# A change to a kernel

A Trainium2 kernel in raw Bass. Each change is traced through the code before it is run; then its result is given, and at the end why.

## The inputs

From the reference program:

~~~python
kernel_name = 'mk_adaln_ffn_d1_seqx_r8_f2ea4c'
~~~

The reference program's inputs, by name, type and shape:

~~~text
x: float32 [32, 32, 256]
itok_B_0_6: int32 [32]
L0_cond_W: float32 [256, 256]
L0_cond_A: float32 [8, 16, 256]
L0_cond_Bm: float32 [8, 256, 16]
L0_cond_scalings: float32 [8]
L0_ffn_w_gate: float32 [8, 256]
L0_ffn_w1: float32 [8, 704, 256]
L0_ffn_w2: float32 [8, 256, 704]
L0_ffn_w3: float32 [8, 704, 256]
~~~

## The kernel

This version passes the check below. Parts that the changes do not touch are left out, as marked.

~~~python
from contextlib import ExitStack
import concourse.bass as bass
from concourse import mybir
P = 128
TOKENS = 1024
DIM = 256
KC = DIM // P
HALF = 512
HALVES = TOKENS // HALF
BATCH, SEQ = 32, 32
ADAPTERS, RANK = 8, 16
EXPERTS = 8
HIDDEN = 704
FULL = HIDDEN // P
TAIL = HIDDEN - FULL * P
TILES = TOKENS // P
PAIRS = EXPERTS // 2
TOP = 2
ITEM_COLS = 2 * KC * P
TAILS_AT = FULL * ITEM_COLS
DOWN_AT = TAILS_AT + KC * 2 * TAIL
W_COLS = DOWN_AT + FULL * DIM
STACK_AT = W_COLS
HI_COLS = W_COLS + DIM
SLOT_COLS = HI_COLS + W_COLS
RING = 4
RING_SHIFT = 2
PIECES = [slice(0, 2 * ITEM_COLS), slice(2 * ITEM_COLS, DOWN_AT), slice(DOWN_AT, W_COLS)]
RAW_LOADS = [16, 16, 48]
PK_A = 0
PK_W = PK_A + KC * P
# ... lines 32 to 38 stand in the diff
WIDTH = [4 * P, 4 * P, 3 * P]
UNITS = [2 * P, 2 * P, P + TAIL]
CHOICES = TOP * TILES
SELECTED = 1
# ... lines 43 to 54 stand in the diff
            0.0031588352285325527, 1.2130615711212158, 310.5437927246094, 39749.59375]
KEY_OFFSET = 8.0 * (1 - LUT_MIN / 2)
ROUND_SIGNED = 1.5 * 2.0 ** 23
ROUND_POSITIVE = 2.0 ** 23
# ... lines 59 to 65 left out
U32 = mybir.dt.uint32
AX_X = mybir.AxisListType.X
# ... lines 68 to 73 stand in the diff
        def ps(name):
            return ctx.enter_context(nc.psum_tensor(name, [P, HALF], F32))
        def sem(name):
            return ctx.enter_context(nc.semaphore(name))
        zeros = sb("zeros", [P, P], F32R)
        ident = sb("ident", [P, P])
        before = sb("before", [P, P], F16)
        ones = sb("ones", [P, P], F16)
        iota_r = sb("iota_r", [P, P, CHOICES], U16)
        iota_s = sb("iota_s", [P, SLOTS + 1, CHOICES], U16)
        token_id = sb("token_id", [P, CHOICES], F16)
        spare_row = sb("spare_row", [P, SLOTS + 1])
# ... lines 86 to 89 left out
        rs = sb("rs", [P, 4, TILES])
# ... lines 91 to 97 left out
        ends_i = sb("ends_i", [P, EXPERTS], I32)
# ... lines 99 to 110 left out
        src_i = sb("src_i", [P, SLOTS + 1], U32)
        dst_a = sb("dst_a", [P, SLOTS + 1])
        dst_b = sb("dst_b", [P, SLOTS + 1])
# ... lines 114 to 119 stand in the diff
        adapter_f = sb("adapter_f", [P, 1])
        adapter_mask = sb("adapter_mask", [P, BATCH])
        rows = sb("rows", [P, SLOTS, DIM])
# ... lines 123 to 128 left out
        tail_hi = [sb(f"tail_hi{i}", [P, DIM], F32R) for i in range(2)]
        raw = sb("raw", [P, HI_COLS])
        stage = rows[:, SLOTS - HI_COLS // DIM:, :].rearrange("p s d -> p (s d)")
        with ExitStack() as early:
            def sb_early(name, shape, dt=F32):
                return early.enter_context(nc.sbuf_tensor(name, shape, dt))
# ... lines 135 to 138 left out
            pk_hi = sb_early("pk_hi", [P, PK_G], F32R)
            pk_lo = sb_early("pk_lo", [P, PK_G], F32R)
# ... lines 141 to 155 stand in the diff
        xt = ps("xt")
# ... lines 157 to 162 stand in the diff
        zeros_ready = sem("zeros_ready")
        consts_ready = sem("consts_ready")
# ... lines 165 to 168 left out
        xa_done = sem("xa_done")
# ... lines 170 to 177 stand in the diff
        logits_made = sem("logits_made")
# ... lines 179 to 188 left out
        src_ready = sem("src_ready")
        dst_done = sem("dst_done")
        dst_ready = sem("dst_ready")
        slots_ready = sem("slots_ready")
# ... lines 193 to 198 stand in the diff
        whi_step = sem("whi_step")
        ring_free = sem("ring_free")
# ... lines 201 to 203 left out
        xs_lo_ready = sem("xs_lo_ready")
        gu_done = sem("gu_done")
        silu_done = sem("silu_done")
        hid_done = sem("hid_done")
        ht_done = sem("ht_done")
        h_hi_ready = sem("h_hi_ready")
        h_lo_ready = sem("h_lo_ready")
        down_done = sem("down_done")
        y_out = sem("y_out")
        scattered = sem("scattered")
        x_back_in = sem("x_back_in")
        y_in = [sem(f"y_in{i}") for i in range(TILES // 2)]
# ... lines 216 to 222 stand in the diff
            return slice(h * HALF, (h + 1) * HALF)
        def as_f32(ap):
            return ap.bitcast(F32)
        def ring_at(e):
            return ((e + RING_SHIFT) % RING) * SLOT_COLS
        def hi_part(e, cols):
            return w_all[:, ring_at(e) + cols.start:ring_at(e) + cols.stop]
        def lo_part(e, cols):
            return w_all[:, ring_at(e) + HI_COLS + cols.start:ring_at(e) + HI_COLS + cols.stop]
        def stack_part(e, half):
# ... lines 233 to 243 stand in the diff
        c_bank = [gu[t // 2][:, (t % 2) * DIM:(t % 2 + 1) * DIM] for t in range(TILES)]
# ... lines 245 to 248 left out
        src_at, occ_at, second_at = 128, 256, 256 + SLOTS + 1
        block = ctx.enter_context(nc.Block())
        @block.sync
        def _(sp):
            for kc in range(KC):
# ... lines 254 to 283 stand in the diff
            nc.gpsimd.memset(as_f32(g_both[:, :, :]), 0.0).then_inc(zeros_ready, 1)
            nc.gpsimd.memset(ident[:, :], 0.0).then_inc(pool_step, 1)
            nc.gpsimd.memset(before[:, :], 1.0).then_inc(pool_step, 1)
            nc.gpsimd.memset(lower[:, :, :], float(P)).then_inc(pool_step, 1)
            nc.gpsimd.iota(adapter_i[:, :], [[0, 1]], base=0, channel_multiplier=1)
            pool.wait_ge(pool_step, 3)
# ... lines 290 to 312 left out
            def gather(s):
                nc.gpsimd.indirect_dma_start(
                    out=rows[:, s, :], out_offset=None, in_=c_dram[:, :],
                    in_offset=bass.IndirectOffsetOnAxis(ap=src_i[:, s:s + 1], axis=0)).then_inc(rows_in[s], 16)
            def low(e, k):
# ... lines 318 to 361 stand in the diff
                    nc.gpsimd.tensor_copy(hi_part(e, cols), raw[:, cols]).then_inc(whi_step, 1)
                    pool.wait_ge(whi_step, steps)
# ... lines 364 to 403 stand in the diff
                act.wait_ge(c_out, b + 1)
# ... lines 405 to 407 left out
            copy(pk_hi[:, 0:PK_W], pack[:, 0:PK_W]).then_inc(pk_hi_ready, 1)
# ... lines 409 to 418 stand in the diff
            copy(xa_hi[0][:, :], xa[0][:, :]).then_inc(xa_hi_ready, 1)
            act.wait_ge(g_done, 1)
            act.wait_ge(zeros_ready, 2)
# ... lines 422 to 428 stand in the diff
                copy(logits[:, tok_of(h)], logits_at[h]).then_inc(logits_out, 1)
# ... lines 430 to 439 left out
            expert_tail_hi(1)
# ... lines 441 to 448 stand in the diff
                                         bank[:, :].rearrange("p (a k b) -> p a k b", k=2, b=P)[:, :, 0, :],
                                         ACT.Silu).then_inc(silu_done, 1)
                else:
                    nc.scalar.activation(sg[i % 2][:, 0:P], bank[:, 0:P], ACT.Silu)
                    nc.scalar.activation(sg[i % 2][:, P:P + TAIL], bank[:, 2 * P:2 * P + TAIL],
# ... lines 454 to 467 stand in the diff
                if i < ITEMS:
                    silu(i)
                if j == 1 and s + 1 < SLOTS:
# ... lines 471 to 485 stand in the diff
            def chain(ins):
                steps[0] += 1
                ins.then_inc(dve_step, 1)
                dve.wait_ge(dve_step, steps[0])
            def beside(ins):
                steps[0] += 1
                ins.then_inc(dve_step, 1)
# ... lines 493 to 532 left out
            def full(i):
                return rt[:, i, :]
            def by_tile(ap):
                return ap.rearrange("p (t e) -> p t e", e=EXPERTS)
# ... lines 537 to 555 left out
                                    ALU.is_ge).then_inc(picked_ready, 1)
# ... lines 557 to 564 stand in the diff
            chain(nc.vector.tensor_scalar(filled[:, :], filled[:, :], ROUND_POSITIVE, ROUND_POSITIVE,
# ... lines 566 to 597 left out
            nc.vector.tensor_copy(src_i[:, :], xt[:, src_at:src_at + SLOTS + 1]).then_inc(src_ready, 1)
            chain(nc.vector.tensor_scalar(slot_f[:, :], slot_f[:, :], 1.0, float(EXPERTS), ALU.add, ALU.min))
            chain(nc.vector.tensor_tensor(slot_w[:, :], slot_f[:, :], digits[:, :], ALU.mult))
# ... lines 601 to 613 stand in the diff
                return nc.vector.tensor_tensor(lo_part(e, cols), raw[:, cols], as_f32(hi_part(e, cols)), ALU.subtract)
            def expert_tail_lo(e):
                dve.wait_ge(whi_ready, 4 * e + 4)
                nc.vector.tensor_tensor(stack_part(e, 1), raw_tail(e, LOWER), as_f32(tail_hi[e % 2][LOWER, :]),
# ... lines 618 to 627 stand in the diff
                                        as_f32(xs_hi[s % 2][:, :]), ALU.subtract).then_inc(xs_lo_ready, 1)
# ... lines 629 to 636 stand in the diff
                                            bank[:, :].rearrange("p (a k b) -> p a k b", k=2, b=P)[:, :, 1, :],
                                            sg[i % 2][:, :].rearrange("p (a b) -> p a b", b=P),
                                            ALU.mult).then_inc(hid_done, 1)
                else:
                    nc.vector.tensor_tensor(hid[i % HBUFS][:, 0:P], bank[:, P:2 * P], sg[i % 2][:, 0:P], ALU.mult)
                    nc.vector.tensor_tensor(
# ... lines 643 to 645 left out
                        ALU.mult).then_inc(hid_done, 1)
            def hidden_lo(i):
                dve.wait_ge(h_hi_ready, i + 1)
# ... lines 649 to 662 stand in the diff
                                              full(poly).unsqueeze(1).broadcast_to([P, TOP, TILES * EXPERTS]),
# ... lines 664 to 671 left out
                chain(nc.vector.reciprocal(rs[:, total, :], weight_sum[:, :]))
# ... lines 673 to 679 stand in the diff
                if i < ITEMS:
# ... lines 681 to 683 left out
                if 1 <= i <= ITEMS:
# ... lines 685 to 706 stand in the diff
# ... lines 707 to 712 left out
            def adapters(h):
# ... lines 714 to 723 left out
                for kc in range(KC):
                    pe.wait_ge(x_lo_ready, kc + 1 if h == 0 else KC + 1)
# ... lines 726 to 749 stand in the diff
                last.then_inc(g_done, 1)
            def base(t):
# ... lines 752 to 773 left out
            def turn_logits(h):
                pe.wait_ge(logits_out, h + 1)
                for t in range(h * TILES // HALVES, (h + 1) * TILES // HALVES):
                    last = nc.tensor.transpose(turned_logits[:, 2 * EXPERTS * t:2 * EXPERTS * (t + 1)],
# ... lines 778 to 784 stand in the diff
# ... lines 785 to 824 left out
            last.then_inc(dst_done, 1)
            pe.wait_ge(c_out, TILES // 2)
            for _ in range(KEEP_WARM):
# ... lines 828 to 835 stand in the diff
            def moving(at, offset, count):
                cols = w_all[:, bass.ds(at + offset, count * 2 * P)]
                return cols.rearrange("p (a b) -> p a b", b=2 * P)[:, :, 0:P]
            def gate_up(i, at):
                s, j = step_of(i)
                if j == 0:
# ... lines 842 to 849 stand in the diff
                stay_hi, stay_lo = xs_hi[s % 2], xs_lo[s % 2]
                for kc in range(KC):
# ... lines 852 to 857 stand in the diff
                    last = nc.tensor.matmul(out, stay_lo[:, kc * P:(kc + 1) * P], moving(at, first + kc * P, n),
                                            start=False, stop=kc == KC - 1)
# ... lines 860 to 867 stand in the diff
                last.then_inc(ht_done, 1)
            def down(i, at):
                s, j = step_of(i)
                pe.wait_ge(h_lo_ready, i + 1)
                if i == 0:
                    pe.wait_ge(dst_ready, 1)
                elif j == 0:
                    pe.wait_ge(y_out, s)
                out = ya[:, 0:DIM]
                for q in range(2):
                    stay_hi = h_hi[i % HBUFS][:, q * P:(q + 1) * P]
                    stay_lo = h_lo[i % HBUFS][:, q * P:(q + 1) * P]
                    if j == 2 and q == 1:
                        w_stack = w_all[:, bass.ds(at + STACK_AT, DIM)]
                        nc.tensor.matmul(out, stay_hi, w_stack, start=False, stop=False)
                        last = nc.tensor.matmul(out, stay_lo, w_stack, start=False, stop=True)
                    else:
                        cols = DOWN_AT + (2 * j + q) * DIM
                        w_h = w_all[:, bass.ds(at + cols, DIM)]
                        w_l = w_all[:, bass.ds(at + HI_COLS + cols, DIM)]
                        nc.tensor.matmul(out, stay_hi, w_l, start=j == q == 0, stop=False)
                        nc.tensor.matmul(out, stay_hi, w_h, start=False, stop=False)
                        last = nc.tensor.matmul(out, stay_lo, w_h, start=False, stop=False)
                last.then_inc(down_done, 1)
            def load_words():
# ... lines 893 to 933 stand in the diff
    from concourse.bass_utils import run_bass_kernel_spmd
    def chunked(a):
        return a.reshape(KC, P, *a.shape[1:]).swapaxes(0, 1)
    x = np.asarray(inputs["x"]).reshape(TOKENS, DIM)
    scal = np.repeat(np.asarray(inputs["L0_cond_scalings"]), RANK).reshape(P, 1)
    pack = np.concatenate([
        chunked(np.asarray(inputs["L0_cond_A"]).reshape(ADAPTERS * RANK, DIM).T).reshape(P, KC * P),
# ... lines 941 to 947 stand in the diff
    full = np.stack([gate[:, :, :body], up[:, :, :body]])
    full = full.reshape(2, EXPERTS, KC, P, FULL, P).transpose(1, 3, 4, 0, 2, 5).reshape(EXPERTS, P, TAILS_AT)
# ... lines 950 to 969 left out
~~~

## The check

Each version is built for the chip and then run in the instruction-level simulator with its race detector on. The run must end, and the outputs must be finite and agree with the reference within bounds. A version can fail by a data race, a semaphore race, a deadlock, NaN or inf, wrong values, a read of memory that it has not written, or a refusal by the build. The simulator fills memory that was never written with NaN and refuses most reads of bytes that still belong to an earlier tile.

## Change 1, to the kernel above

~~~diff
--- before.py
+++ after.py
@@ -32,7 +32,9 @@
 PK_B = PK_W + KC * DIM
 PK_G = PK_B + DIM
 PK_S = PK_G + KC * EXPERTS
-PK_COLS = PK_S + 1
+PK_WT = PK_S + 1
+PK_BT = PK_WT + KC * DIM
+PK_COLS = PK_BT + KC * P
 SLOTS = (TOP * TOKENS + EXPERTS * (P - 1)) // P
 STEPS = 3
 ITEMS = SLOTS * STEPS
@@ -43,12 +45,17 @@
 GU_BANKS = 4
 HBUFS = 3
 WARM_UP = 11
+DIRECT = 3
+SENT = SLOTS - DIRECT
 KEEP_WARM = 16
 PER_WORD = 6
 WORDS = (SLOTS + 1) // PER_WORD
 BITS = 4
-GATHERED = [(0, 4), (4, 10), (10, 16), (16, SLOTS)]
+GATHERED = [(0, 4), (4, 6), (6, 10), (10, 14), (14, 18), (18, 21), (21, SLOTS), (SLOTS, SLOTS)]
+SCATTERED = {4: (0, 2), 5: (2, 5), 6: (5, 6), 7: (6, 7)}
+PACE = 44
 STAGED = 1
+STAGED_LOW = 3
 Q_IN = 128.0
 LUT_MIN = -128.0
 EXP_POLY = [1.2659316303564871e-11, 9.735014572243017e-09, 6.169693278934574e-06,
@@ -68,6 +75,7 @@
 def moe_kernel(nc, x_dram, pack_dram, idx_dram, w_dram, wtail_dram, comb_dram, out_dram):
     c_dram = nc.dram_tensor("cond_rows", (TOKENS, DIM), F32, kind="Internal").ap()
     y_dram = nc.dram_tensor("expert_rows", (TOP * TOKENS + SLOTS * P, DIM), F32, kind="Internal").ap()
+    share_dram = nc.dram_tensor("shares", (P * TOP * TILES, 1), F32, kind="Internal").ap()
     with ExitStack() as ctx:
         def sb(name, shape, dt=F32):
             return ctx.enter_context(nc.sbuf_tensor(name, shape, dt))
@@ -114,6 +122,9 @@
         dst_i = sb("dst_i", [P, SLOTS + 1], U32)
         weight = sb("weight", [P, CHOICES])
         weight_sum = sb("weight_sum", [P, TILES])
+        share_at = sb("share_at", [P, 3, DIRECT], U32)
+        share = sb("share", [P, DIRECT])
+        place = sb("place", [P, DIRECT])
         idx = sb("idx", [P, BATCH], I32)
         idx_f = sb("idx_f", [P, BATCH])
         adapter_i = sb("adapter_i", [P, 1], I32)
@@ -141,15 +152,25 @@
             xa = [sb_early(f"xa{i}", [P, HALF]) for i in range(HALVES)]
             xa_hi = [sb_early(f"xa_hi{i}", [P, HALF], F32R) for i in range(HALVES)]
             xa_lo = [sb_early(f"xa_lo{i}", [P, HALF], F32R) for i in range(HALVES)]
-            w_t = sb_early("w_t", [P, KC, KC, P])
-            b_t = sb_early("b_t", [P, KC, P])
             c_rows = sb_early("c_rows", [P, TILES, DIM])
             g_both = sb_early("g_both", [P, KC + 1, P], F32R)
             logits = sb_early("logits", [P, TOKENS])
+        with ExitStack() as under:
+            at_stack = ((STAGED_LOW + RING_SHIFT) % RING) * SLOT_COLS + STACK_AT
+            under.enter_context(nc.sbuf_tensor("under_raw_low", [P, at_stack], F32))
+            raw_low_tail = under.enter_context(nc.sbuf_tensor("raw_low_tail", [P, DIM], F32))
+            raw_low = under.enter_context(nc.sbuf_tensor("raw_low", [P, W_COLS], F32))
         w_all = sb("w_all", [P, RING * SLOT_COLS], F32R)
         y_back = rows[:, 0:TOP * TILES, :].rearrange("p (k t) d -> p k t d", k=TOP)
         x_back = raw[:, 0:KC * TOKENS].rearrange("p (c t) -> p c t", c=KC)
         out_sb = raw[:, KC * TOKENS:2 * KC * TOKENS].rearrange("p (c t) -> p c t", c=KC)
+        here = ((EXPERTS // 2 + RING_SHIFT) % RING) * SLOT_COLS
+        hot_out = w_all[:, here:here + DIRECT * TOKENS].rearrange("p (l t) -> p l t", l=DIRECT)
+        here += DIRECT * TOKENS
+        y_hi = w_all[:, here:here + DIRECT * DIM].rearrange("p (l d) -> p l d", l=DIRECT)
+        here += DIRECT * DIM
+        y_lo = w_all[:, here:here + DIRECT * DIM].rearrange("p (l d) -> p l d", l=DIRECT)
+        tokens = iota_r[:, 0:TOKENS // CHOICES, :].rearrange("p a b -> p (a b)")
         gu = [ps(f"gu{i}") for i in range(GU_BANKS)]
         ht = [ps(f"ht{i}") for i in range(2)]
         ya = ps("ya")
@@ -157,6 +178,7 @@
         x_in = [sem(f"x_in{i}") for i in range(3)]
         pack_a_in = sem("pack_a_in")
         pack_in = sem("pack_in")
+        pack_w_in = sem("pack_w_in")
         idx_in = sem("idx_in")
         raw_in = [sem(f"raw_in{k}") for k in range(len(PIECES))]
         pool_step = sem("pool_step")
@@ -170,8 +192,6 @@
         xa_masked = sem("xa_masked")
         xa_hi_ready = sem("xa_hi_ready")
         xa_lo_ready = sem("xa_lo_ready")
-        turned = sem("turned")
-        turned_out = sem("turned_out")
         g_done = sem("g_done")
         g_hi_ready = sem("g_hi_ready")
         g_lo_ready = sem("g_lo_ready")
@@ -193,6 +213,7 @@
         rows_in = [sem(f"rows_in{s}") for s in range(SLOTS)]
         whi_ready = sem("whi_ready")
         stage_in = [sem(f"stage_in{k}") for k in range(len(PIECES))]
+        raw_low_in = [sem(f"raw_low_in{k}") for k in range(len(PIECES))]
         raw_free = [sem(f"raw_free{k}") for k in range(len(PIECES))]
         w_split0 = sem("w_split0")
         w_ready = sem("w_ready")
@@ -216,7 +237,13 @@
         y1_scaled = sem("y1_scaled")
         mixed = sem("mixed")
         weight_ready = sem("weight_ready")
-        out_turned = sem("out_turned")
+        rows_zeroed = sem("rows_zeroed")
+        share_out = sem("share_out")
+        share_at_ready = sem("share_at_ready")
+        share_in = sem("share_in")
+        places_ready = sem("places_ready")
+        y_hi_ready = sem("y_hi_ready")
+        joined = sem("joined")
         out_ready = sem("out_ready")
         out_stored = sem("out_stored")
         def tok_of(h):
@@ -233,11 +260,13 @@
             at = ring_at(e) + STACK_AT
             return w_all[half * TAIL:(half + 1) * TAIL, at:at + DIM]
         def from_raw(e):
-            return stage if e == STAGED else raw
+            return stage if e == STAGED else raw_low if e == STAGED_LOW else raw
         def raw_tail(e, part=slice(0, P)):
-            return from_raw(e)[part, W_COLS:HI_COLS]
+            return raw_low_tail[part, :] if e == STAGED_LOW else from_raw(e)[part, W_COLS:HI_COLS]
+        def landed_of(e):
+            return stage_in if e == STAGED else raw_low_in if e == STAGED_LOW else raw_in
         def turn_of(e):
-            return e if e < STAGED else e - 1
+            return 0 if e in (STAGED, STAGED_LOW) else e - (e > STAGED) - (e > STAGED_LOW)
         LOWER = slice(TAIL, 2 * TAIL)
         def step_of(i):
             return i // STEPS, i % STEPS
@@ -254,30 +283,38 @@
                 sp.dma_start(x[:, kc, 0:HALF], x_dram[:, kc, 0:HALF]).then_inc(x_in[kc], 16)
             sp.dma_start(x[:, :, HALF:], x_dram[:, :, HALF:]).then_inc(x_in[2], 16)
             def raw_weights(e):
-                into, landed = (stage, stage_in) if e == STAGED else (raw, raw_in)
+                landed = landed_of(e)
                 for k, cols in enumerate(PIECES):
-                    if e != STAGED and turn_of(e):
+                    if turn_of(e):
                         sp.wait_ge(raw_free[k], turn_of(e))
-                    sp.dma_start(into[:, cols], w_dram[e, :, cols]).then_inc(landed[k], 16)
+                    sp.dma_start(from_raw(e)[:, cols], w_dram[e, :, cols]).then_inc(landed[k], 16)
                 for half in range(2):
                     sp.dma_start(raw_tail(e, slice(half * TAIL, (half + 1) * TAIL)),
                                  wtail_dram[e // 2, (e % 2) * TAIL:(e % 2 + 1) * TAIL, :]).then_inc(landed[2], 16)
-            for e in range(EXPERTS):
+            raw_weights(0)
+            raw_weights(1)
+            sp.wait_ge(rows_in[1], 16)
+            raw_weights(2)
+            raw_weights(STAGED_LOW)
+            sp.dma_start(y_dram[0:TOP * TOKENS, :].rearrange("(p r) (h d) -> p (r h) d", p=P, h=KC),
+                         as_f32(zeros[:, :]).unsqueeze(1).broadcast_to(
+                             [P, TOP * TILES * KC, P])).then_inc(rows_zeroed, 16)
+            for e in range(4, EXPERTS):
                 raw_weights(e)
             for k in range(len(PIECES)):
-                sp.wait_ge(raw_free[k], EXPERTS - 1)
+                sp.wait_ge(raw_free[k], EXPERTS - 2)
             sp.dma_start(x_back, x_dram[:, :, :]).then_inc(x_back_in, 16)
-            sp.wait_ge(scattered, 16 * SLOTS)
+            sp.wait_ge(scattered, 16 * SENT)
             back = y_dram[0:TOP * TOKENS, :].rearrange("(k t p) d -> k p t d", k=TOP, p=P)
             for b in range(TILES // 2):
                 for k in range(TOP):
                     sp.dma_start(y_back[:, k, 2 * b:2 * b + 2, :],
                                  back[k, :, 2 * b:2 * b + 2, :]).then_inc(y_in[b], 16)
-            for b in range(TILES // 2):
+            for b in range(KC * HALVES):
                 sp.wait_ge(out_ready, b + 1)
-                tok = slice(2 * b * P, (2 * b + 2) * P)
-                sp.dma_start(out_dram[:, :, tok], out_sb[:, :, tok]).then_inc(out_stored, 16)
-            sp.wait_ge(out_stored, 16 * (TILES // 2))
+                h, c = b // KC, b % KC
+                sp.dma_start(out_dram[:, c, tok_of(h)], out_sb[:, c, tok_of(h)]).then_inc(out_stored, 16)
+            sp.wait_ge(out_stored, 16 * KC * HALVES)
         @block.gpsimd
         def _(pool):
             nc.gpsimd.memset(as_f32(zeros[:, :]), 0.0).then_inc(zeros_ready, 1)
@@ -318,44 +355,58 @@
                 cols = PIECES[k]
                 return nc.gpsimd.tensor_tensor(lo_part(e, cols), from_raw(e)[:, cols], as_f32(hi_part(e, cols)),
                                                ALU.subtract)
-            def tail_low(e, gathered):
-                for s in range(*gathered):
+            def gathered_beside(e, k):
+                return range(GATHERED[e][0] + k, GATHERED[e][1], len(PIECES))
+            def tail_low(e):
+                recent = gathered_beside(e - 1, 2) if e > 1 else range(*GATHERED[0])
+                for s in [*recent, *gathered_beside(e, 0), *gathered_beside(e, 1)]:
                     pool.wait_ge(rows_in[s], 16)
+                if e in SCATTERED:
+                    pool.wait_ge(scattered, 16 * (SCATTERED[e][0] + min(2, SCATTERED[e][1] - SCATTERED[e][0])))
                 return nc.gpsimd.tensor_tensor(stack_part(e, 1), raw_tail(e, LOWER), as_f32(tail_hi[e % 2][LOWER, :]),
                                                ALU.subtract)
-            pool.wait_ge(whi_ready, 1)
-            low(0, 0).then_inc(w_split0, 1)
-            pool.wait_ge(w_split0, 1)
-            pool.sem_inc(raw_free[0], 1)
             pool.wait_ge(src_ready, 1)
             pool.wait_ge(c_stored, 16 * (TILES // 2))
             for s in range(*GATHERED[0]):
                 gather(s)
-            for e in (1, 2):
+            def scatter(s):
+                pool.wait_ge(dst_ready, 1)
+                pool.wait_ge(rows_zeroed, 16)
+                pool.wait_ge(y_out, s + 1)
+                nc.gpsimd.indirect_dma_start(
+                    out=y_dram[:, :], out_offset=bass.IndirectOffsetOnAxis(ap=dst_i[:, s:s + 1], axis=0),
+                    in_=rows[:, s, :], in_offset=None).then_inc(scattered, 16)
+            def beside_piece(e, k):
+                for s in gathered_beside(e, k):
+                    gather(s)
+                if e in SCATTERED and SCATTERED[e][0] + k < SCATTERED[e][1]:
+                    scatter(SCATTERED[e][0] + k)
+            pool.wait_ge(w_ready, 1)
+            for e in (1, 2, 3):
                 for k in range(len(PIECES)):
                     pool.wait_ge(whi_ready, 4 * e + k + 1)
                     ins = low(e, k)
                     if k == 2:
                         ins.then_inc(low_done, 1)
-                    elif e != STAGED:
+                    elif from_raw(e) is raw:
                         ins.then_inc(raw_free[k], 1)
+                    if k < 2:
+                        beside_piece(e, k)
                 pool.wait_ge(low_done, e)
                 pool.wait_ge(whi_ready, 4 * e + 4)
                 pool.wait_ge(w_ready, e)
-                tail_low(e, GATHERED[e - 1]).then_inc(w_ready, 1)
+                tail_low(e).then_inc(w_ready, 1)
                 pool.wait_ge(w_ready, e + 1)
-                if e != STAGED:
+                if from_raw(e) is raw:
                     pool.sem_inc(raw_free[2], 1)
-                for s in range(*GATHERED[e]):
-                    gather(s)
+                beside_piece(e, 2)
             steps = 0
-            for e in range(3, EXPERTS):
-                if e >= RING:
-                    pool.wait_ge(slots_ready, 1)
-                    last = nc.gpsimd.value_load(ends_i[0:1, e - RING:e - RING + 1], min_val=1, max_val=SLOTS)
-                    pool.wait_ge(down_done, last * STEPS)
-                    pool.sem_inc(ring_free, 1)
-                    pool.wait_ge(ring_free, e - RING + 1)
+            for e in range(RING, EXPERTS):
+                pool.wait_ge(slots_ready, 1)
+                last = nc.gpsimd.value_load(ends_i[0:1, e - RING:e - RING + 1], min_val=1, max_val=SLOTS)
+                pool.wait_ge(down_done, last * STEPS)
+                pool.sem_inc(ring_free, 1)
+                pool.wait_ge(ring_free, e - RING + 1)
                 for k, cols in enumerate(PIECES):
                     steps += 1
                     pool.wait_ge(raw_in[k], RAW_LOADS[k] * (turn_of(e) + 1))
@@ -364,40 +415,48 @@
                     ins = low(e, k)
                     if k < 2:
                         ins.then_inc(raw_free[k], 1)
+                        beside_piece(e, k)
                 steps += 2
                 nc.gpsimd.tensor_copy(tail_hi[e % 2][:, :], raw_tail(e)).then_inc(whi_step, 1)
                 nc.gpsimd.tensor_copy(stack_part(e, 0), raw_tail(e, slice(0, TAIL))).then_inc(whi_step, 1)
                 pool.wait_ge(whi_step, steps)
-                tail_low(e, GATHERED[e - 1] if e - 1 < len(GATHERED) else (0, 0)).then_inc(w_ready, 1)
+                tail_low(e).then_inc(w_ready, 1)
                 pool.wait_ge(w_ready, e + 1)
                 pool.sem_inc(raw_free[2], 1)
-                if e < len(GATHERED):
-                    for s in range(*GATHERED[e]):
-                        gather(s)
-            pool.wait_ge(dst_ready, 1)
-            for s in range(SLOTS):
-                pool.wait_ge(y_out, s + 1)
+                beside_piece(e, 2)
+            nc.gpsimd.iota(tokens, [[1, TOKENS]], base=0, channel_multiplier=0,
+                           allow_small_or_imprecise_dtypes=True).then_inc(pool_step, 1)
+            pool.wait_ge(share_at_ready, 1)
+            pool.wait_ge(share_out, 16)
+            for l in range(DIRECT):
                 nc.gpsimd.indirect_dma_start(
-                    out=y_dram[:, :], out_offset=bass.IndirectOffsetOnAxis(ap=dst_i[:, s:s + 1], axis=0),
-                    in_=rows[:, s, :], in_offset=None).then_inc(scattered, 16)
+                    out=share[:, l:l + 1], out_offset=None, in_=share_dram[:, :],
+                    in_offset=bass.IndirectOffsetOnAxis(ap=share_at[:, 2, l:l + 1], axis=0)).then_inc(share_in, 16)
+            for s in range(SCATTERED[EXPERTS - 1][1], SENT):
+                pool.wait_ge(hid_done, s + PACE)
+                scatter(s)
+            pool.wait_ge(pool_step, 4)
+            for l in range(DIRECT):
+                nc.gpsimd.tensor_scalar(hot_out[:, l, :], tokens, place[:, l:l + 1], None,
+                                        ALU.is_equal).then_inc(places_ready, 1)
         @block.scalar
         def _(act):
             act.dma_start(pack[:, 0:PK_W], pack_dram[:, 0:PK_W]).then_inc(pack_a_in, 16)
-            act.dma_start(pack[:, PK_W:], pack_dram[:, PK_W:]).then_inc(pack_in, 16)
+            act.dma_start(pack[:, PK_G:], pack_dram[:, PK_G:]).then_inc(pack_in, 16)
             act.dma_start(idx[:, :], idx_dram[:, :]).then_inc(idx_in, 16)
+            act.dma_start(pack[:, PK_W:PK_G], pack_dram[:, PK_W:PK_G]).then_inc(pack_w_in, 16)
             nc.scalar.preload_act_table(ACT.Silu)
             def copy(out, in_):
                 return nc.scalar.activation(out, in_, ACT.Copy)
             def expert_hi(e, k):
                 cols = PIECES[k]
-                act.wait_ge(stage_in[k] if e == STAGED else raw_in[k],
-                            RAW_LOADS[k] * (1 if e == STAGED else turn_of(e) + 1))
+                act.wait_ge(landed_of(e)[k], RAW_LOADS[k] * (turn_of(e) + 1))
                 copy(hi_part(e, cols), from_raw(e)[:, cols]).then_inc(whi_ready, 1)
             def expert_tail_hi(e):
                 copy(stack_part(e, 0), raw_tail(e, slice(0, TAIL)))
                 if e >= 2:
                     act.wait_ge(w_ready, e - 1)
-                copy(tail_hi[e % 2][:, :], raw_tail(e)).then_inc(whi_ready, 1)
+                copy(tail_hi[e % 2][LOWER, :], raw_tail(e, LOWER)).then_inc(whi_ready, 1)
             def c_copy(b):
                 act.wait_ge(c_done, b + 1)
                 copy(c_rows[:, 2 * b:2 * b + 2, :].rearrange("p t d -> p (t d)"), gu[b][:, :]).then_inc(c_out, 1)
@@ -409,10 +468,6 @@
             for kc in range(KC):
                 act.wait_ge(x_in[kc], 16)
                 copy(x_hi[:, kc, 0:HALF], x[:, kc, 0:HALF]).then_inc(x_hi_ready, 1)
-            act.wait_ge(turned, 1)
-            copy(w_t[:, :, :, :].rearrange("p a b c -> p (a b c)"), xt[:, :]).then_inc(turned_out, 1)
-            act.wait_ge(turned, 2)
-            copy(b_t[:, :, :].rearrange("p a b -> p (a b)"), gu[3][:, 0:DIM]).then_inc(turned_out, 1)
             act.wait_ge(x_in[2], 16)
             copy(x_hi[:, :, HALF:], x[:, :, HALF:]).then_inc(x_hi_ready, 1)
             act.wait_ge(xa_masked, 1)
@@ -422,7 +477,7 @@
             copy(g_both[:, :, 0:EXPERTS], g_at.rearrange("p (c e) -> p c e", e=EXPERTS)).then_inc(g_hi_ready, 1)
             act.wait_ge(xa_masked, 2)
             copy(xa_hi[1][:, :], xa[1][:, :]).then_inc(xa_hi_ready, 1)
-            act.wait_ge(pack_in, 16)
+            act.wait_ge(pack_w_in, 16)
             copy(pk_hi[:, PK_W:], pack[:, PK_W:PK_G]).then_inc(pk_hi_ready, 1)
             for h in range(HALVES):
                 act.wait_ge(logits_made, h + 1)
@@ -441,8 +496,6 @@
             def silu(i):
                 s, j = step_of(i)
                 act.wait_ge(gu_done, i + 1)
-                if i >= 2:
-                    act.wait_ge(hid_done, i - 1)
                 bank = gu[i % GU_BANKS]
                 if j < 2:
                     nc.scalar.activation(sg[i % 2][:, :].rearrange("p (a b) -> p a b", b=P),
@@ -454,14 +507,20 @@
                                          ACT.Silu).then_inc(silu_done, 1)
             def slot_hi(s):
                 act.wait_ge(xt_done, s + 1)
-                if s >= 2:
-                    act.wait_ge(gu_done, STEPS * (s - 1))
                 copy(xs_hi[s % 2][:, :], xt[:, 0:DIM]).then_inc(xs_hi_ready, 1)
             def hidden_hi(i):
                 act.wait_ge(ht_done, i + 1)
-                if i >= HBUFS:
-                    act.wait_ge(down_done, i - HBUFS + 1)
                 copy(h_hi[i % HBUFS][:, :], ht[i % 2][:, 0:2 * P]).then_inc(h_hi_ready, 1)
+            def scale_first(b):
+                act.wait_ge(y_in[b], 32)
+                for t in (2 * b, 2 * b + 1):
+                    nc.scalar.activation(y_back[:, 0, t, :], y_back[:, 0, t, :], ACT.Copy,
+                                         scale=weight[:, t:t + 1]).then_inc(y1_scaled, 1)
+            def direct_hi(s):
+                act.wait_ge(down_done, STEPS * (s + 1))
+                act.wait_ge(share_in, 16 * DIRECT)
+                nc.scalar.activation(y_hi[:, s - SENT, :], ya[:, 0:DIM], ACT.Copy,
+                                     scale=share[:, s - SENT:s - SENT + 1]).then_inc(y_hi_ready, 1)
             slot_hi(0)
             for i in range(ITEMS + 1):
                 s, j = step_of(i)
@@ -471,15 +530,22 @@
                     slot_hi(s + 1)
                 if i >= 1:
                     hidden_hi(i - 1)
-                if 3 <= i < 6:
-                    expert_hi(2, i - 3)
+                if 2 <= i < 5:
+                    expert_hi(2, i - 2)
                 if i == 5:
                     expert_tail_hi(2)
-            act.wait_ge(weight_ready, 1)
-            for t in range(TILES):
-                act.wait_ge(y_in[t // 2], 32)
-                nc.scalar.activation(y_back[:, 0, t, :], y_back[:, 0, t, :], ACT.Copy,
-                                     scale=weight[:, t:t + 1]).then_inc(y1_scaled, 1)
+                if 5 <= i < 8:
+                    expert_hi(3, i - 5)
+                if i == 8:
+                    expert_tail_hi(3)
+                if i == 12:
+                    act.wait_ge(weight_ready, 1)
+                    act.dma_start(share_dram.rearrange("(p j) o -> p (j o)", p=P), weight[:, :]).then_inc(share_out, 16)
+                if j == 1 and SENT <= s - 1:
+                    direct_hi(s - 1)
+                if ITEMS - 4 <= i < ITEMS:
+                    scale_first(i - (ITEMS - 4))
+            direct_hi(SLOTS - 1)
         @block.vector
         def _(dve):
             steps = [0]
@@ -557,8 +623,12 @@
             beside(nc.vector.tensor_tensor(by_tile(mask[:, 0, :]), by_tile(full(key)), spread(key_1), ALU.is_equal))
             chain(nc.vector.tensor_tensor(by_tile(mask[:, 1, :]), by_tile(full(key)), spread(key_2), ALU.is_equal))
             chain(nc.vector.tensor_scalar(full(poly), full(z), EXP_POLY[0], None, ALU.mult))
-            for c in EXP_POLY[1:-2]:
+            for c in EXP_POLY[1:-1]:
                 chain(nc.vector.scalar_tensor_tensor(full(poly), full(poly), c, full(z), ALU.add, ALU.mult))
+            chain(nc.vector.tensor_scalar(full(poly), full(poly), EXP_POLY[-1], -0.5, ALU.add, ALU.add))
+            chain(nc.vector.tensor_scalar(full(poly), full(poly), ROUND_POSITIVE, ROUND_POSITIVE,
+                                          ALU.add, ALU.subtract))
+            chain(nc.vector.tensor_reduce(rs[:, total, :], by_tile(full(poly)), AX_X, ALU.add))
             dve.wait_ge(ranks_done, 1)
             chain(nc.vector.tensor_scalar(filled[:, :], xt[:, rank_cols:rank_cols + EXPERTS], 1.0 / P,
                                           (P - 1.0) / (2 * P), ALU.mult, ALU.add))
@@ -601,13 +671,23 @@
             chain(nc.vector.tensor_reduce(words_f[:, :], slot_w[:, :].rearrange("p (w i) -> p w i", i=PER_WORD),
                                           AX_X, ALU.add))
             nc.vector.tensor_copy(words[:, :], words_f[:, :]).then_inc(slots_ready, 1)
-            dve.wait_ge(dst_done, 1)
-            dve.wait_ge(src_ready, 1)
-            beside(nc.vector.scalar_tensor_tensor(dst_a[:, :], ya[:, second_at:second_at + SLOTS + 1], float(TOKENS),
-                                                  src_i[:, :], ALU.mult, ALU.add))
-            chain(nc.vector.scalar_tensor_tensor(dst_b[:, :], ya[:, occ_at:occ_at + SLOTS + 1], 1.0,
-                                                 spare_row[:, :], ALU.subtract, ALU.mult))
-            nc.vector.tensor_tensor(dst_i[:, :], dst_a[:, :], dst_b[:, :], ALU.subtract).then_inc(dst_ready, 1)
+            def destinations():
+                dve.wait_ge(dst_done, 1)
+                dve.wait_ge(src_ready, 1)
+                beside(nc.vector.scalar_tensor_tensor(dst_a[:, :], ya[:, second_at:second_at + SLOTS + 1],
+                                                      float(TOKENS), src_i[:, :], ALU.mult, ALU.add))
+                chain(nc.vector.scalar_tensor_tensor(dst_b[:, :], ya[:, occ_at:occ_at + SLOTS + 1], 1.0,
+                                                     spare_row[:, :], ALU.subtract, ALU.mult))
+                nc.vector.tensor_tensor(dst_i[:, :], dst_a[:, :], dst_b[:, :], ALU.subtract).then_inc(dst_ready, 1)
+                beside(nc.vector.tensor_tensor(place[:, :], src_i[:, SENT:SLOTS], dst_b[:, SENT:SLOTS], ALU.subtract))
+                beside(nc.vector.tensor_scalar(share_at[:, 0, :], src_i[:, SENT:SLOTS], P - 1, 4,
+                                               ALU.bitwise_and, ALU.logical_shift_left))
+                chain(nc.vector.tensor_scalar(share_at[:, 1, :], src_i[:, SENT:SLOTS], 7, None,
+                                              ALU.logical_shift_right))
+                chain(nc.vector.tensor_tensor(share_at[:, 1, :], share_at[:, 1, :], share_at[:, 0, :], ALU.add))
+                nc.vector.scalar_tensor_tensor(share_at[:, 2, :], ya[:, second_at + SENT:second_at + SLOTS],
+                                               float(TILES), share_at[:, 1, :],
+                                               ALU.mult, ALU.add).then_inc(share_at_ready, 1)
             def expert_lo(e, k):
                 cols = PIECES[k]
                 dve.wait_ge(whi_ready, 4 * e + k + 1)
@@ -618,10 +698,6 @@
                                         ALU.subtract).then_inc(w_ready, 1)
                 dve.wait_ge(w_ready, e + 1)
                 dve.sem_inc(raw_free[2], 1)
-            dve.wait_ge(w_split0, 1)
-            expert_lo(0, 1).then_inc(w_split0, 1)
-            dve.wait_ge(w_split0, 2)
-            dve.sem_inc(raw_free[1], 1)
             def slot_lo(s):
                 dve.wait_ge(xs_hi_ready, s + 1)
                 nc.vector.tensor_tensor(xs_lo[s % 2][:, :], xt[:, 0:DIM],
@@ -629,8 +705,6 @@
             def hidden(i):
                 s, j = step_of(i)
                 dve.wait_ge(silu_done, i + 1)
-                if i >= HBUFS:
-                    dve.wait_ge(ht_done, i - HBUFS + 1)
                 bank = gu[i % GU_BANKS]
                 if j < 2:
                     nc.vector.tensor_tensor(hid[i % HBUFS][:, :].rearrange("p (a b) -> p a b", b=P),
@@ -649,14 +723,21 @@
                 nc.vector.tensor_tensor(h_lo[i % HBUFS][:, :], ht[i % 2][:, 0:2 * P], as_f32(h_hi[i % HBUFS][:, :]),
                                         ALU.subtract).then_inc(h_lo_ready, 1)
             def slot_out(s):
-                dve.wait_ge(down_done, STEPS * (s + 1))
-                nc.vector.tensor_copy(rows[:, s, :], ya[:, 0:DIM]).then_inc(y_out, 1)
+                if s < SENT:
+                    dve.wait_ge(down_done, STEPS * (s + 1))
+                    nc.vector.tensor_copy(rows[:, s, :], ya[:, 0:DIM]).then_inc(y_out, 1)
+                else:
+                    dve.wait_ge(y_hi_ready, s - SENT + 1)
+                    nc.vector.scalar_tensor_tensor(y_lo[:, s - SENT, :], ya[:, 0:DIM],
+                                                   share[:, s - SENT:s - SENT + 1], as_f32(y_hi[:, s - SENT, :]),
+                                                   ALU.mult, ALU.subtract).then_inc(y_out, 1)
+            def mix(b):
+                for t in (2 * b, 2 * b + 1):
+                    dve.wait_ge(y1_scaled, t + 1)
+                    nc.vector.scalar_tensor_tensor(y_back[:, 1, t, :], y_back[:, 1, t, :],
+                                                   weight[:, TILES + t:TILES + t + 1], y_back[:, 0, t, :],
+                                                   ALU.mult, ALU.add).then_inc(mixed, 1)
             def weights_of_choices():
-                chain(nc.vector.scalar_tensor_tensor(full(poly), full(poly), EXP_POLY[-2], full(z), ALU.add, ALU.mult))
-                chain(nc.vector.tensor_scalar(full(poly), full(poly), EXP_POLY[-1], -0.5, ALU.add, ALU.add))
-                chain(nc.vector.tensor_scalar(full(poly), full(poly), ROUND_POSITIVE, ROUND_POSITIVE,
-                                              ALU.add, ALU.subtract))
-                chain(nc.vector.tensor_reduce(rs[:, total, :], by_tile(full(poly)), AX_X, ALU.add))
                 chain(nc.vector.tensor_scalar(rs[:, total, :], rs[:, total, :], 1.0, None, ALU.max))
                 chain(nc.vector.reciprocal(rs[:, most, :], rs[:, total, :]))
                 chain(nc.vector.tensor_tensor(masked[:, :, :], mask[:, :, :],
@@ -673,7 +754,14 @@
                 nc.vector.tensor_tensor(by_choice, by_choice,
                                         rs[:, total, :].unsqueeze(1).broadcast_to([P, TOP, TILES]),
                                         ALU.mult).then_inc(weight_ready, 1)
+            for k in range(2):
+                expert_lo(0, k).then_inc(w_split0, 1)
+                dve.wait_ge(w_split0, k + 1)
+                dve.sem_inc(raw_free[k], 1)
+            destinations()
             weights_of_choices()
+            expert_lo(0, 2)
+            expert_tail_lo(0)
             slot_lo(0)
             for i in range(ITEMS + 2):
                 s, j = step_of(i)
@@ -685,22 +773,14 @@
                     hidden_lo(i - 1)
                 if i >= 4 and j == 1:
                     slot_out(s - 1)
-                if i == 0:
-                    expert_lo(0, 2)
-                    expert_tail_lo(0)
-            dve.wait_ge(weight_ready, 1)
-            for t in range(TILES):
-                dve.wait_ge(y1_scaled, t + 1)
-                nc.vector.scalar_tensor_tensor(y_back[:, 1, t, :], y_back[:, 1, t, :], weight[:, TILES + t:TILES + t + 1],
-                                               y_back[:, 0, t, :], ALU.mult, ALU.add).then_inc(mixed, 1)
-                if t % 2 == 1:
-                    b = t // 2
-                    tok = slice(2 * b * P, (2 * b + 2) * P)
-                    dve.wait_ge(out_turned, b + 1)
-                    if b == 0:
-                        dve.wait_ge(x_back_in, 16)
-                    nc.vector.tensor_tensor(out_sb[:, :, tok], gu[b][:, :].rearrange("p (c t) -> p c t", c=KC),
-                                            x_back[:, :, tok], ALU.add).then_inc(out_ready, 1)
+                if ITEMS - 4 <= i < ITEMS:
+                    mix(i - (ITEMS - 4))
+            dve.wait_ge(x_back_in, 16)
+            for b in range(KC * HALVES):
+                h, c = b // KC, b % KC
+                dve.wait_ge(joined, b + 1)
+                nc.vector.tensor_tensor(out_sb[:, c, tok_of(h)], gu[b][:, :], x_back[:, c, tok_of(h)],
+                                        ALU.add).then_inc(out_ready, 1)
         @block.tensor
         def _(pe):
             wide_zeros = zeros[:, :].unsqueeze(1).broadcast_to([P, HALF // P, P])
@@ -726,24 +806,12 @@
                     last = nc.tensor.matmul(ht[h][:, :], small(PK_A, P, P, kc)[0], x_lo[:, kc, tok],
                                             start=False, stop=kc == KC - 1)
                 last.then_inc(xa_done, 1)
-            def turn_small():
-                pe.wait_ge(consts_ready, 1)
+            def router_of_x():
                 pe.wait_ge(pack_in, 16)
-                for oc in range(KC):
-                    for kc in range(KC):
-                        at = PK_W + kc * DIM + oc * P
-                        last = nc.tensor.transpose(xt[:, (oc * KC + kc) * P:(oc * KC + kc + 1) * P],
-                                                   pack[:, at:at + P], ident[:, :])
-                last.then_inc(turned, 1)
-                for oc in range(KC):
-                    last = nc.tensor.transpose(gu[3][:, oc * P:(oc + 1) * P],
-                                               pack[:, PK_B + oc * P:PK_B + (oc + 1) * P], ident[:, :])
-                last.then_inc(turned, 1)
-            def router_of_x():
-                pe.wait_ge(turned_out, 2)
                 for c in range(KC + 1):
                     for oc in range(KC):
-                        w_c = w_t[:, oc, c, :] if c < KC else b_t[:, oc, :]
+                        at = PK_WT + oc * DIM + c * P if c < KC else PK_BT + oc * P
+                        w_c = pack[:, at:at + P]
                         last = nc.tensor.matmul(g_at[:, c * EXPERTS:(c + 1) * EXPERTS], w_c,
                                                 pack[:, PK_G + oc * EXPERTS:PK_G + (oc + 1) * EXPERTS],
                                                 start=oc == 0, stop=oc == KC - 1, skip_group_check=True)
@@ -778,7 +846,6 @@
                                                logits[0:2 * EXPERTS, t * P:(t + 1) * P],
                                                ident[0:2 * EXPERTS, 0:2 * EXPERTS])
                 return last
-            turn_small()
             adapters(0)
             router_of_x()
             adapters(1)
@@ -828,8 +895,6 @@
                 nc.tensor.matmul(gu[GU_BANKS - 1][:, :], zeros[:, :], wide_zeros, start=True, stop=True)
             def turn_slot(s):
                 pe.wait_ge(rows_in[s], 16)
-                if s >= 1:
-                    pe.wait_ge(xs_lo_ready, s)
                 for kc in range(KC):
                     last = nc.tensor.transpose(xt[:, kc * P:(kc + 1) * P], rows[:, s, kc * P:(kc + 1) * P], ident[:, :])
                 last.then_inc(xt_done, 1)
@@ -842,8 +907,6 @@
                     pe.wait_ge(xs_hi_ready, s + 1)
                 if i < GU_BANKS:
                     pe.wait_ge(c_out, i + 1)
-                else:
-                    pe.wait_ge(hid_done, i - GU_BANKS + 1)
                 out = gu[i % GU_BANKS][:, 0:WIDTH[j]]
                 n = WIDTH[j] // P
                 first = j * 2 * ITEM_COLS
@@ -852,6 +915,8 @@
                     for part in (HI_COLS, 0):
                         nc.tensor.matmul(out, stay_hi[:, kc * P:(kc + 1) * P], moving(at, part + first + kc * P, n),
                                          start=kc == 0 and part == HI_COLS, stop=False)
+                if j == 2 and s + 1 < SLOTS:
+                    at_of[s + 1] = slot_code(s + 1)
                 if j == 0:
                     pe.wait_ge(xs_lo_ready, s + 1)
                 for kc in range(KC):
@@ -860,8 +925,6 @@
                 last.then_inc(gu_done, 1)
             def turn_hidden(i):
                 pe.wait_ge(hid_done, i + 1)
-                if i >= 2:
-                    pe.wait_ge(h_lo_ready, i - 1)
                 for q in range(2):
                     last = nc.tensor.transpose(ht[i % 2][:, q * P:(q + 1) * P], hid[i % HBUFS][:, q * P:(q + 1) * P],
                                                ident[:, :])
@@ -893,41 +956,60 @@
                 pe.wait_ge(slots_ready, 1)
                 return [nc.tensor.value_load(words[0:1, w:w + 1], min_val=0, max_val=(1 << (BITS * PER_WORD)) - 1)
                         for w in range(WORDS)]
-            def slot_base(s):
-                if s == 0:
-                    return ring_at(0)
+            def slot_code(s):
                 code = pe.snap((word[s // PER_WORD] >> (BITS * (s % PER_WORD))) & ((1 << BITS) - 1))
-                pe.wait_ge(w_ready, code)
-                return pe.snap(((code + (RING_SHIFT - 1)) & (RING - 1)) * SLOT_COLS)
+                return code, pe.snap(((code + (RING_SHIFT - 1)) & (RING - 1)) * SLOT_COLS)
+            def join(b, l, first=False, last=False):
+                h, c = b // KC, b % KC
+                for part in (y_lo, y_hi):
+                    ins = nc.tensor.matmul(gu[b][:, :], part[:, l, c * P:(c + 1) * P], hot_out[:, l, tok_of(h)],
+                                           start=first and part is y_lo, stop=last and part is y_hi,
+                                           skip_group_check=True)
+                return ins
+            def turn_sent(t):
+                pe.wait_ge(mixed, t + 1)
+                for c in range(KC):
+                    b = t // (TILES // HALVES) * KC + c
+                    at = t % (TILES // HALVES) * P
+                    nc.tensor.matmul(gu[b][:, at:at + P], y_back[:, 1, t, c * P:(c + 1) * P], ident[:, :],
+                                     is_transpose=True, start=False, stop=False, skip_group_check=True)
             word = load_words()
-            at_of = {}
+            at_of = {0: (None, ring_at(0))}
             turn_slot(0)
             for i in range(ITEMS + 2):
                 s, j = step_of(i)
                 if i < ITEMS:
-                    if j == 0:
-                        at_of[s] = slot_base(s)
+                    code, at = at_of[s]
+                    if j == 0 and s:
+                        pe.wait_ge(w_ready, code)
                     if i == 0:
                         pe.wait_ge(w_split0, 1)
                     if i == 1:
                         pe.wait_ge(w_split0, 2)
-                    gate_up(i, at_of[s])
+                    gate_up(i, at)
                 if j == 1 and s + 1 < SLOTS:
                     turn_slot(s + 1)
+                if i == ITEMS:
+                    pe.wait_ge(places_ready, DIRECT)
+                    pe.wait_ge(y_out, SENT + 1)
+                    for b in range(1, KC * HALVES):
+                        join(b, 0, first=True)
                 if 1 <= i <= ITEMS:
                     turn_hidden(i - 1)
+                if i == ITEMS + 1:
+                    join(0, 0, first=True)
+                    pe.wait_ge(y_out, SLOTS - 1)
+                    for b in range(KC * HALVES):
+                        join(b, 1)
                 if i >= 2:
                     if i == 2:
                         pe.wait_ge(w_ready, 1)
-                    down(i - 2, at_of[(i - 2) // STEPS])
-            for b in range(TILES // 2):
-                pe.wait_ge(mixed, 2 * b + 2)
-                for c in range(KC):
-                    for t in range(2):
-                        at = (c * 2 + t) * P
-                        last = nc.tensor.transpose(gu[b][:, at:at + P], y_back[:, 1, 2 * b + t, c * P:(c + 1) * P],
-                                                   ident[:, :])
-                last.then_inc(out_turned, 1)
+                    down(i - 2, at_of[(i - 2) // STEPS][1])
+            for t in range(TILES):
+                turn_sent(t)
+            pe.wait_ge(y_out, SLOTS)
+            for b in range(KC * HALVES):
+                join(b, DIRECT - 1, last=True).then_inc(joined, 1)
 def kernel(**inputs):
     import numpy as np
     import concourse.bacc as bacc
@@ -941,7 +1023,10 @@
         chunked(np.asarray(inputs["L0_cond_W"]).T).reshape(P, KC * DIM),
         np.asarray(inputs["L0_cond_Bm"]).transpose(0, 2, 1).reshape(ADAPTERS * RANK, DIM),
         chunked(np.asarray(inputs["L0_ffn_w_gate"]).T).reshape(P, KC * EXPERTS),
-        scal], axis=1)
+        scal,
+        chunked(np.asarray(inputs["L0_cond_W"])).reshape(P, KC * DIM),
+        chunked(np.asarray(inputs["L0_cond_Bm"]).transpose(1, 0, 2).reshape(DIM, ADAPTERS * RANK)).reshape(P, KC * P)],
+        axis=1)
     w1, w2, w3 = (np.asarray(inputs[f"L0_ffn_w{i}"]) for i in (1, 2, 3))
     body = FULL * P
     gate, up = w1.transpose(0, 2, 1), w3.transpose(0, 2, 1)
~~~

### Trace

1. Hunks in order.
- Constants: `PK_WT`/`PK_BT`, `DIRECT = 3`, `SENT = 20`, new `GATHERED`, `SCATTERED`, `PACE`, `STAGED_LOW = 3`.
- Memory: `share_dram`, `share_at`, `share`, `place`; `w_t`/`b_t` go; `raw_low`, `raw_low_tail` lie under `w_all`; `hot_out`, `y_hi`, `y_lo` are views of `w_all`; `tokens` views `iota_r`.
- Semaphores: three removed, eleven added.
- SP: expert 3 loads to `raw_low`, rows of `y_dram` zeroed, output stored per bank.
- Pool: gathers and scatters interleaved, `share` gathers, one-hots.
- ACT: `pack_w_in`, expert 3 high parts, `scale_first`, `direct_hi`; waits dropped.
- DVE: `destinations`, earlier exp tail, `y_lo`, `mix`; waits dropped.
- PE: `turn_small` gone, joins in `gu[0..3]`, waits dropped.
- Host: two more pack blocks.

2. Sizes. `ITEM_COLS` = 512, `DOWN_AT` = 2816, `W_COLS` = 4096, `HI_COLS` = 4352, `SLOT_COLS` = 8448, `SLOTS` = 23, `ITEMS` = 69. `PK_COLS` grows by 768 columns, and the removed `w_t` (512) and `b_t` (256) give 768 back. The new tiles hold 15 words per partition, and a full total cannot be formed.

3. Does `raw_low` match its slot? Expert 3 sits at ring index (3+2)%4 = 1. `at_stack` = 8448+4096, so `raw_low_tail` is exactly expert 3's stack and `raw_low` its low part. `low(3, k)` is therefore in place, element for element, after `pool.wait_ge(whi_ready, 4 * e + k + 1)`. The tail copy and subtraction are also in place on their own partition halves. The narrower `tail_hi[e % 2][LOWER, :]` covers all that the subtraction reads.

4. Can the `raw_low` load land on live early buffers? SP issues it after `sp.wait_ge(rows_in[1], 16)`. That gather follows `src_ready` and `pool.wait_ge(c_stored, 16 * (TILES // 2))`, so routing and the stores of `c_rows` are over. The load has its own semaphores, with `turn_of(3)` = 0.

5. Turns through `raw`: experts 0, 2, 4, 5, 6, 7 give turns 0, 1, 2, 3, 4, 5. Six frees per piece match `EXPERTS - 2`. Expert 0's frees come from DVE; the next is Pool's, after a load which waited for the first. Increments stay ordered.

6. Stage occupies `rows` slots 6 to 22. Beside expert 1 only slots 4 and 5 are gathered. Slot 6 comes with e = 2, after `w_ready` reached 2, when expert 1 has been read.

7. Scatter counts: e = 4 waits 32 with two issued; e = 5 waits 64 with four; e = 6 waits 96 with six; e = 7 waits 112 with seven. Each wait asks for everything issued, so partial completions cannot satisfy it. The last total is 320 = 16·20. `scatter(4)` at e = 5 needs slot 4, whose expert is at most 4 if every expert owns a slot, and that was released at the end of e = 4. No cycle shows.

8. Dropped PE waits. `gate_up(i)` reuses bank i%4: `turn_hidden(i-2)` one trip earlier waited `hid_done` i-1, above the old i-3. `turn_slot(s)` runs after the j = 0 `xs_lo_ready` wait for s-1. `turn_hidden(n)` follows `down(n-2)`, which waited `h_lo_ready` n-1. All are implied.

9. Dropped ACT and DVE waits. `silu(i)` waits `gu_done` i+1, issued after PE met `hid_done` i-1, so `sg` is free. `slot_hi(s)` waits `xt_done`, issued after `gate_up(3s-2)`; the Trainium skill's TensorE page says matmuls complete in program order, so item 3s-4 is done. `hidden_hi(i)` waits `ht_done`, after `down(i-3)`. `hidden(i)` has `turn_hidden(i-3)` behind it.

10. With `turn_small` goes `pe.wait_ge(consts_ready, 1)` before using `ident`. The remaining constant waits and the `adapter_i` consumer are in omitted lines. `adapter_i` itself carries no increment, so its consumer must wait on a later Pool event; the printed lines do not expose a gap.

11. `router_of_x`: the old transposed block was W[oc·128+q, c·128+p]; `chunked(W)` at `PK_WT + oc * DIM + c * P` holds the same. `Bm.transpose(1, 0, 2)` gives the same for `PK_BT`. `pack[:, PK_G:]` covers both under `pack_in`.

12. `destinations` raises `dst_ready` and then still reads `ya` columns 300 to 302 for `share_at`. Could `down(0)` write that bank meanwhile? At i = 2 PE first meets `pe.wait_ge(w_ready, 1)`, and `down` waits `h_lo_ready`. Both come from later DVE work, behind the chained waits of `weights_of_choices`. Closed.

13. Share index: (tok & 127)·16 + (tok >> 7) + 8·second matches `weight` stored as p·16 + k·8 + t. Operands of the bit operations are U32. Empty slots take a place displaced by `spare_row`; its values are set out of sight. The DVE chain separates the dependent steps.

14. `hot_out` begins at ring index 2, expert 4's slot, and the three views take 4608 of 8448 columns. Pool writes it after `scatter(19)`, hence `y_out` 20; slots 20 to 22 belong to experts 5 to 7 when each owns a slot. `y_hi` comes later still. `tokens` waits `pool_step` 4; omitted lines could hold further increments, but none is printed.

15. Tail liveness. ACT at i = 65 waits `y_in[0]`, needing `y_out` 20, made by DVE at i = 61, and `hid_done` 63. `direct_hi(20)` at i = 64 needs `down(62)`, which PE reaches with ACT's i = 63 work. `down(66)` needs `y_out` 22, made at i = 67. `direct_hi(22)` and `slot_out(22)` follow `down(68)` at i = 70. Everything advances.

16. Joins. At i = 69 banks 1 to 3 held items 65 to 67; PE already met `hid_done` 68. Bank 0 starts at i = 70, after `hid_done` 69. ACT reads `ya` before DVE through `y_hi_ready`, and PE's next start waits `y_out`.

17. Do the transposes add? `turn_sent` uses `is_transpose=True, start=False` on FP32 over columns that `join(b, 0, first=True)` set. The skill's PSUM page denies accumulation to 1- and 2-byte transposes, and says an fp32 transpose set its bits; the FP32 case here should add. Bank t//4·2+c and column (t%4)·128 match the final join and output order. `joined` b+1 releases one bank to DVE while PE writes the next.

18. Zeroing of `y_dram`: 32 runs of 128 per partition equal 16 rows of 256. Each scatter waits `rows_zeroed`, so direct choices read back as zero and are added by the joins.

19. No fault is established. The riskiest new access is `hot_out` over expert 4's weights, closed by `pool.wait_ge(y_out, s + 1)` up to s = 19; the FP32 accumulating transpose and the omitted constant waits are the remaining doubts. The forecast is that the version passes.

Verdict before the run: it passes the check (chance of passing: 73 in 100).

### Result

The version passed the check.

## Why change 1 passed

A near version failed with a data race:

~~~text
RaceCondition: Single-core race (core 0)
READ(raw_low_tail) without proper synchronization with prior op WRITE(w_all) which is Activation instruction #65, but this READ is only synchronized with Activation instructions through #58.
Prior Instruction I-702 : ACT Activation out=[dt.float32r@w_all_set+12544:[[33792, 64], [1, 256]]] in=[dt.float32@raw_low_tail_set:[[256, 64], [1, 256]], 0, 1, 0] func=ActivationFunctionType.Copy 
Current Instruction I-704 : ACT Activation wait:S[w_ready]>=2 out=[dt.float32r@tail_hi1_set:[[256, 128], [1, 256]]] in=[dt.float32@raw_low_tail_set:[[256, 128], [1, 256]], 0, 1, 0] func=ActivationFunctionType.Copy  update:S[whi_ready]++1
~~~

From that version to this one:

~~~diff
--- before.py
+++ after.py
@@ -457,5 +457,5 @@
                 if e >= 2:
                     act.wait_ge(w_ready, e - 1)
-                copy(tail_hi[e % 2][:, :], raw_tail(e)).then_inc(whi_ready, 1)
+                copy(tail_hi[e % 2][LOWER, :], raw_tail(e, LOWER)).then_inc(whi_ready, 1)
             def c_copy(b):
                 act.wait_ge(c_done, b + 1)
~~~

The change lays `raw_low_tail` over expert 3's own stack: `at_stack` = 8448 + 4096 = 12544, the offset in the message's `w_all_set+12544`. So in `expert_tail_hi(3)` the first copy, `copy(stack_part(e, 0), raw_tail(e, slice(0, TAIL)))`, writes partitions 0 to 63 of the very bytes that `raw_tail(3)` names.

In the near version the next ACT copy read all 128 partitions through `raw_tail(e)`, so it read the 64 just written. Its only wait, `act.wait_ge(w_ready, e - 1)`, is the `w_ready>=2` of I-704, and says nothing about I-702. The message names that pair: a read of `raw_low_tail` after a write of `w_all`, both on Activation.

The passing version reads `raw_tail(e, LOWER)`, partitions 64 to 127, which I-702 never touches. Nothing is lost: `tail_low` and `expert_tail_lo` use only `tail_hi[e % 2][LOWER, :]`.

In the kernel before the change the full-width read was safe, because every expert's raw tail lay in `raw` or `stage`, apart from the stack.

The rule, from the message: a later read on the same engine of bytes just written needs a wait or an explicit drain that covers that write. On a chip the near version's affected rows are never used, so harm is unlikely (not run).

The trace in hindsight. The forecast was right. Step 3 decided it: it put `raw_low_tail` exactly on expert 3's stack, noted that copy and subtraction keep to their own partition halves, and that the `LOWER` copy covers all that is read. It did not spell out that a full-width read would follow the ACT write of partitions 0 to 63 without a wait, and step 19 ranked `hot_out` as the riskiest access instead. Steps 10 and 14 rested in part on left-out lines, and step 17 inferred that an FP32 transpose adds. The pass settles these for the simulator; it does not settle the FP32 transpose on a chip.

To carry over. When a source buffer is moved to overlap its destination, check each later read of that source, on the same engine too, for partitions that an earlier in-place write has already changed.
